# A change to a kernel

A Trainium2 kernel in Tile for eight cores. Each change is traced through the code before it is run; then its result is given, and at the end why.

## The inputs

From the reference program:

~~~python
kernel_name = 'mk_macaron_d2_jaxref_r8_5faf2a'
~~~

The reference program's inputs, by name, type and shape, before any split over the cores:

~~~text
L0_attn_x: bfloat16 [4, 512, 128]
L0_attn_W_DQ: bfloat16 [128, 32]
L0_attn_W_UQ: bfloat16 [32, 128]
L0_attn_W_QR: bfloat16 [32, 64]
L0_attn_W_DKV: bfloat16 [128, 32]
L0_attn_W_UK: bfloat16 [32, 128]
L0_attn_W_UV: bfloat16 [32, 128]
L0_attn_W_KR: bfloat16 [128, 4]
L0_attn_W_O: bfloat16 [128, 128]
L0_ffn_router_w: bfloat16 [128, 8]
L0_ffn_expert_bias: bfloat16 [8]
L0_ffn_w1: bfloat16 [8, 128, 128]
L0_ffn_w2: bfloat16 [8, 128, 128]
L0_ffn_w3: bfloat16 [8, 128, 128]
L0_ffn_sw1: bfloat16 [128, 128]
L0_ffn_sw2: bfloat16 [128, 128]
L0_ffn_sw3: bfloat16 [128, 128]
L1_attn_gate_W: bfloat16 [1152, 128]
L1_attn_value_W: bfloat16 [128, 128]
L1_attn_gamma: bfloat16 [128]
L1_attn_beta: bfloat16 [128]
L1_ffn_W_in: bfloat16 [2040, 128]
L1_ffn_b_in: bfloat16 [2040]
L1_ffn_W_out: bfloat16 [128, 2040]
~~~

## The kernel

This version passes the check below. Parts that the changes do not touch are left out, as marked.

~~~python
import numpy as np
import ml_dtypes
import concourse.bass as bass
from concourse import mybir
F32 = mybir.dt.float32
BF16 = mybir.dt.bfloat16
I32 = mybir.dt.int32
ALU = mybir.AluOpType
ACTF = mybir.ActivationFunctionType
AX = mybir.AxisListType
GROUPS = [list(range(8))]
SHIFTS = (0, -32, -16, -4, -1, 1, 4, 16, 32)
BIG = float(2 ** 20)
SCALE = float(1.0 / np.sqrt(np.float32(12.0)))
HALO = 32
LIM = 76.0 ** 2
def input_shard_spec():
    return {"L0_attn_x": (("core_a", "core_b"), None, None)}
def _tables():
    inv = 10000.0 ** (-np.arange(0, 4, 2, dtype=np.float64) / 4)
    pos = np.arange(512, dtype=np.float64)
    ang = pos[:, None] * inv
# ... lines 23 to 34 left out
    for order in ((3, 0, 2, 1), (2, 1, 0, 0)):
        q = np.concatenate([blk(tq, k) for k in order[:2]], 1)
        k_ = np.concatenate([blk(tk, k) for k in order], 1)
        rope.append(np.tile(np.concatenate([q, k_], 1), (4, 1)))
# ... lines 39 to 43 left out
    def anc(n):
        out = []
        while n > 0:
            p = (n - 1) // 2
            out.append((p, (n - 1) % 2))
            n = p
        return out
# ... lines 51 to 64 left out
    sel = np.stack([np.tile([1.0, 0.0], (128, 1)), np.tile([0.0, 1.0], (128, 1))])
# ... lines 66 to 69 left out
        masks.append(np.concatenate([np.concatenate(r, 1) for r in lay], 1))
# ... lines 71 to 78 left out
def kernel(tc, ins, outs):
# ... lines 80 to 88 left out
    pid = nc.partition_id()
    hid = pid % 2
    V, A, G, PE = nc.vector, nc.scalar, nc.gpsimd, nc.tensor
    def nosync(later, earlier):
        tc.add_manual_dep(
            later.ins, earlier.ins.name,
            mybir.DependencyInfo(mybir.DependencyClass.NoSync, mybir.DependencyReason.DATA),
            reason="psum group order",
        )
# ... lines 98 to 102 left out
    ):
        def wt(shape, dt, name):
            return wp.tile(shape, dt, name=name)
        def bank(shape, dt, name):
            return bp.tile(shape, dt, name=name, tag="bk")
        def st(shape, dt, name, bufs=4):
            return sp.tile(shape, dt, name=name, tag=name.split("@")[0], bufs=bufs)
# ... lines 110 to 120 left out
        ident = const[:, 0:128]
# ... lines 122 to 132 left out
        def wload(t, n, e0):
            nc.sync.dma_start(out=t[:, e0:e0 + 4, :], in_=ins["L0_ffn_w" + n][e0:e0 + 4, :, :].rearrange("e d h -> d e h"))
# ... lines 135 to 180 left out
        gw = wt([128, 9, 128], BF16, "gw")
        vw = wt([128, 128], BF16, "vw")
        gam = wt([128, 128], BF16, "gam")
        bet = wt([128, 128], BF16, "bet")
        def late_loads():
            V.memset(gw[:, 0, 0:1], 0.0)
            g_ = nc.sync.dma_start(out=gw[:], in_=ins["L1_attn_gate_W"][:, :].rearrange("(n e) d -> e n d", n=9))
            for t, src in ((vw, ins["L1_attn_value_W"][:, :]), (gam, ins["L1_attn_gamma"][:].partition_broadcast(128)),
                           (bet, ins["L1_attn_beta"][:].partition_broadcast(128))):
                nosync(nc.sync.dma_start(out=t[:], in_=src), g_)
        rwh = wt([128, 8], BF16, "rwh")
        A.mul(rwh[:], rw[:], 0.5)
        hF = [wt([128, 128], BF16, "hF%d" % i) for i in range(4)]
# ... lines 194 to 204 left out
        def warm(n, after=None):
            ps = bank([128, 512], F32, "warm%d" % n_warm[0])
            n_warm[0] += 1
            for _ in range(n):
                m = PE.matmul(ps[:], lhsT=wz[:, 0:128], rhs=wz[:], start=True, stop=True)
                if after is not None:
                    nosync(m, after)
        warm(8)
        last = {}
        def ln_stats(x, name, s6=None):
            mv = st([128, 2], F32, "mv@" + name)
            rs = st([128, 1], F32, "rs@" + name)
            if s6 is None:
                s6 = st([128, 6], F32, "s6@" + name)
                V.bn_stats(s6[:], x)
            V.bn_aggr(mv[:], s6[:])
            V.tensor_scalar(rs[:], mv[:, 1:2], 1e-5, None, op0=ALU.add)
            last["pow"] = G.tensor_tensor(rs[:], rs[:], neghalf[:], op=ALU.pow)
            return mv, rs
        def dum(n, cols=256):
            ps = bank([128, 512], F32, "dum%d" % n_warm[0])
            n_warm[0] += 1
            for _ in range(n):
                PE.matmul(ps[:, 0:cols], lhsT=wz[:, 0:128], rhs=wz[:, 0:cols], start=True, stop=True)
        def ln_x(x, mv, name):
            xm = st([128, 128], BF16, "xm@" + name)
            V.tensor_scalar(xm[:], x, mv[:, 0:1], None, op0=ALU.subtract)
            return xm
        def ln_h(x, name, stats=None, xm=None):
            mv, rs = stats or ln_stats(x, name)
            xm = xm or ln_x(x, mv, name)
            dg = st([128, 128], BF16, "dg@" + name)
            V.tensor_scalar(dg[:], ident, rs[:], None, op0=ALU.mult)
            return xm, dg
        def ln_t(xd, name, dst=None, rows=128, dve=False):
            ps = bank([128, 128], F32, "hTp@" + name)
            PE.matmul(ps[0:rows, :], lhsT=xd[0][:, 0:rows], rhs=xd[1][:], start=True, stop=True)
            if dst is None:
                dst = st([128, 128], BF16, "hT@" + name)[:]
            last[name] = (V.tensor_copy if dve else A.copy)(dst[0:rows], ps[0:rows, :])
            return dst
        def ln_T(x, name, dst=None, prio=0, rows=128):
            with tc.high_priority(offset=prio):
                return ln_t(ln_h(x, name), name, dst, rows)
# ... lines 249 to 276 left out
        PEM = {mybir.EngineType.PE}
        PVM = {mybir.EngineType.PE, mybir.EngineType.DVE}
        PVA = {mybir.EngineType.PE, mybir.EngineType.DVE, mybir.EngineType.Activation}
        def acc(t, name):
            return ap.tile([128, 512], F32, name=name, tag="acc%d" % t)
        def keep(a, n, cols=256):
            for _ in range(n):
                PE.matmul(a[:, 512 - cols:512], lhsT=wz[:, 0:128], rhs=wz[:, 0:cols], start=False, stop=False, skip_group_check=True)
        def moe_pair(xs, hT2, name, xos, ln, order, k, kg, kl):
# ... lines 286 to 303 left out
            gg, sab = {}, {}
            def AB(t, e0, mid=None):
                nm = "%s%d%d" % (name, t, e0)
                aps = bank([128, 4, 128], F32, nm + "a")
# ... lines 308 to 317 left out
            def GG(t, e0):
                sa, bps = sab[t, e0]
                g = st([128, 4, 128], BF16, "gg4@%s%d%d" % (name, t, e0), 4)
                V.tensor_tensor(g[:], sa[:], bps[:], op=ALU.mult)
                gg[t, e0] = g
            def E8():
                ab = bank([128, 2, 256], F32, name + "ab8")
                PE.matmul(ab[:, 0, :], lhsT=w1[:, 8, :], rhs=hT2[:, :], start=True, stop=True)
                PE.matmul(ab[:, 1, :], lhsT=w3[:, 8, :], rhs=hT2[:, :], start=True, stop=True)
                sa = st([128, 256], BF16, "sa8@" + name, 2)
                A.activation(sa[:], ab[:, 0, :], ACTF.Silu)
                g = st([128, 256], BF16, "gg8@" + name, 2)
                V.tensor_tensor(g[:], sa[:], ab[:, 1, :], op=ALU.mult)
                return g
            def RW(t, e0, E=V):
                nm = "%s%d%d" % (name, t, e0)
                rp = bank([128, 4, 128], F32, nm + "r")
                for j in range(4):
                    PE.matmul(rp[:, j, :], lhsT=wgs[t][:, e0 + j:e0 + j + 1].to_broadcast([128, 128]), rhs=ident, start=True, stop=True)
                R = st([128, 4, 128], BF16, "R@" + nm, 4)
                A.copy(R[:], rp[:])
                g = gg[t, e0]
                return E.tensor_tensor(g[:], g[:], R[:], op=ALU.mult)
            def Y(t, e0):
                for j in range(4):
                    last["y"] = PE.matmul(y[t][:, 0:128], lhsT=gg[t, e0][:, j, :], rhs=w2[:, e0 + j, :], start=False, stop=(e0 == 4 and j == 3), skip_group_check=True)
# ... lines 344 to 362 left out
            Y(0, 4)
            V.scalar_tensor_tensor(xos[0], y[0][:, 0:128], 0.5, xs[0], op0=ALU.mult, op1=ALU.add)
            Y(1, 0)
            Y(1, 4)
            V.scalar_tensor_tensor(xos[1], y[1][:, 0:128], 0.5, xs[1], op0=ALU.mult, op1=ALU.add)
        def flat(a):
            return a.rearrange("p a d -> p (a d)")
        x0 = [flat(xall[:, bass.ds(3 - hid, 1), :]), flat(xall[:, bass.ds(hid, 1), :])]
        x1 = [wt([128, 128], F32, "x1_%d" % t) for t in range(2)]
        hT1 = wt([128, 256], BF16, "hT1")
        with tc.manual_schedule(engines=PVA):
            moe_pair(x0, hT1, "m1", [x1[t][:] for t in range(2)], "ln1", ((1, 0), (0, 4)), lambda: dum(3, 512), lambda: dum(1, 512), 0)
        nosync(G.tensor_copy(wuqp[:, :, 0:8], wuq[:].rearrange("p (h d) -> p h d", h=16)), last["rw"])
        qr_v = wqr[:].rearrange("p (h i e) -> p h i e", h=16, i=2)
        wq_v = wuqp[:, :, 8:24].rearrange("p h (i a e r) -> p h i a e r", i=2, a=2, e=2)
        for i in range(2):
            for r in range(2):
                nosync(G.tensor_copy(wq_v[:, :, i, :, :, r], qr_v[:, :, i, :].unsqueeze(2).to_broadcast([32, 16, 2, 2])), last["rw"])
        kr16 = wt([128, 2, 4, 2], BF16, "kr16")
        nosync(G.tensor_copy(kr16[:], wkr[:].rearrange("p (i e) -> p i e", i=2).unsqueeze(2).to_broadcast([128, 2, 4, 2])), last["rw"])
        G.tensor_copy(wk[:, :, 8:24], kr16[:].rearrange("p i m e -> p (i m e)").unsqueeze(1).to_broadcast([128, 16, 16]))
        nosync(G.memset(brow[0:8, 127:128], 1.0), last["rw"])
        wdT_ps = bank([32, 2, 128], BF16, "wdT_ps")
        PE.transpose(wdT_ps[:, 0, :], wdq[:], ident)
        PE.transpose(wdT_ps[:, 1, :], wdkv[:], ident)
        wdT = wt([32, 2, 128], BF16, "wdT")
        V.tensor_copy(wdT[:], wdT_ps[:])
# ... lines 390 to 393 left out
        wq = wt([128, 512], BF16, "wq")
        A.copy(wq[:], wq_ps[:])
        A.copy(wk[:, :, 0:8], wk_ps[:].rearrange("p (h c) -> p h c", h=16))
        wv_ps = bank([128, 128], F32, "wv_ps")
        PE.matmul(wv_ps[:], lhsT=wdT[:, 1, :], rhs=wuv[:], start=True, stop=True)
        wv = wt([128, 128], BF16, "wv")
        A.copy(wv[:], wv_ps[:])
        wk_f = wk[:].rearrange("p h c -> p (h c)")
        hT = wt([128, 256], BF16, "hTa")
        winT = wt([128, 2, 8, 128], BF16, "winT")
        woutT = wt([128, 2, 8, 128], BF16, "woutT")
        win2 = wt([128, 2, 8, 128], BF16, "win2")
        def wtr(kind, c, q, act=False, after=None):
            ps = bank([128, 4, 128], BF16, "wtr%s%d%d" % (kind, c, q))
            for p in range(4):
                o = 255 * (4 * q + p) + 127 * c
                m = PE.transpose(ps[:, p, :], win2[:, c, 4 * q + p, :] if kind == "i" else wout[:, o:o + 128], ident)
                if after is not None:
                    nosync(m, after)
            last["wtr"] = (A.copy if act else V.tensor_copy)((winT if kind == "i" else woutT)[:, c, 4 * q:4 * q + 4], ps[:])
        def w2sub(c):
            for q in range(4):
                G.tensor_tensor(win2[:, c, 2 * q:2 * q + 2, 0:127], win[:, c, 2 * q:2 * q + 2, 0:127],
                                win[:, c, 2 * q:2 * q + 2, 127:128].to_broadcast([128, 2, 127]), op=ALU.subtract)
        QT = wt([128, 4, 256], BF16, "QT")
        QD = wt([128, 4, 128], BF16, "QD")
        KT = wt([128, 4, 256], BF16, "KT")
        KP = wt([128, 4, 256], BF16, "KP")
        hP = wt([128, 256], BF16, "hP")
        def proj(dst, col, w, src, tab, name):
            ps = bank([128, 4, 128], F32, name)
            for g in range(4):
                PE.matmul(ps[:, g, :], lhsT=w[:, 128 * g:128 * g + 128], rhs=src, start=True, stop=True)
            return V.tensor_tensor(dst[:, :, col:col + 128], ps[:], tab.unsqueeze(1).to_broadcast([128, 4, 128]), op=ALU.mult)
        def vproj(src, kb0, name):
            ps = bank([128, 2, 128], F32, name)
            for j in range(2):
                PE.matmul(ps[:, j, :], lhsT=src[:, 128 * j:128 * j + 128], rhs=wv[:], start=True, stop=True)
            V.tensor_copy(vext[:, kb0:kb0 + 2, :, 0:8], ps[:].rearrange("p j (h d) -> p j h d", h=16))
        o0t = acc(0, "oacc0")
        o0 = o0t[:, 0:144].rearrange("p (h c) -> p h c", h=16)
        o1 = ap.tile([128, 2, 16, 9], F32, name="oacc1", tag="acc1")
        def S(K, kc, Q, qc, half, name):
            pss = [bank([128, 4, 128], F32, name + "%d" % (2 * half + i)) for i in range(2)]
            for g in range(4):
                for i in range(2):
                    r = 2 * half + i
                    PE.matmul(pss[i][:, g, :],
                              lhsT=K[32 * r:32 * r + 32, g, kc:kc + 128],
# ... lines 443 to 445 left out
            for i in range(2):
                pt = st([128, 4, 128], BF16, "pt@" + name + "%d" % (2 * half + i), 10)
                e_ = A.activation(pt[:], pss[i][:], ACTF.Exp, scale=SCALE)
                if "exp" not in last:
                    nosync(e_, pl)
                last["exp"] = e_
                pts.append(pt)
            return pts
        def PV(pts, half, o, kb):
            for i in range(2):
                for g in range(4):
                    h = 4 * g + 2 * half + i
                    PE.matmul(o[:, h, :], lhsT=pts[i][:, g, :], rhs=vext[:, kb, h, :], start=False, stop=False, skip_group_check=True)
        x1m = wt([128, 2, 128], F32, "x1m")
        sq = wt([128, 4, 768], BF16, "sq")
# ... lines 461 to 463 left out
        cnt = wt([1, 1], I32, "cnt")
        with tc.manual_schedule(engines={mybir.EngineType.PE, mybir.EngineType.DVE, mybir.EngineType.Pool}):
            def kp(t):
                proj(KT, 128 * t, wk_f, hT[:, 128 * t:128 * t + 128], rope[:, 256 + 128 * t:384 + 128 * t], "kp%d" % t)
            def qp(t):
                proj(QT, 128 * t, wq, hT[:, 128 * t:128 * t + 128], rope[:, 128 * t:128 * t + 128], "qp%d" % t)
            st0 = ln_stats(x1[0][:], "ln20")
            st1 = ln_stats(x1[1][:], "ln21")
            xd0 = ln_x(x1[0][:], st0[0], "ln20")
            xd1 = ln_x(x1[1][:], st1[0], "ln21")
            PE.matmul(o0t[:, 0:144], lhsT=zrow[:, 0:128], rhs=zrow[:, 0:144], start=True, stop=False, skip_group_check=True)
            PE.matmul(o1[:].rearrange("p a h c -> p (a h c)"), lhsT=zrow[:, 0:128], rhs=zrow[:], start=True, stop=False, skip_group_check=True)
            keep(o0t, 6)
            xd0 = ln_h(x1[0][:], "ln20", st0, xd0)
            ln_t(xd0, "ln20", hT[:, 0:128])
            xd1 = ln_h(x1[1][:], "ln21", st1, xd1)
            keep(o0t, 1)
            ln_t(xd1, "ln21", hT[:, 128:256])
            kp(0)
            qp(0)
            evs = [wt([128, 8, 128], BF16, "every%d" % t) for t in range(2)]
            with tc.collective(replica_groups=GROUPS, shared_outs=[e[:] for e in evs], sems=2) as cc:
                incs = [cc.remote_dma_broadcast_einops(evs[t][:], hT[:, 128 * t:128 * t + 128], remote_sem=cc.sems[t], repeat="R p f -> S p R f")
                        for t in range(2)]
                for t in range(2):
                    cc.wait_inc(cc.sems[t], incs[t], acquire=[evs[t][:]])
            pl = A.preload_act_table_set("exp_and_others")
            nosync(pl, last["ln21"])
            sh = (pid // 2) * 2 + 1 - hid
            ev = [e[:, bass.ds(sh, 1), :].rearrange("p a f -> p (a f)") for e in evs]
            es = wt([128, 2, 128], BF16, "es")
            kp(1)
            late_loads()
            keep(o0t, 3)
            def mask(E, pts):
                for pt in pts:
                    E.tensor_tensor(pt[:], pt[:], tri.unsqueeze(1).to_broadcast([128, 4, 128]), op=ALU.mult)
            def sqr(E, n, X, c):
                E.tensor_tensor(sq[:, :, n:n + 128], X[:, :, c:c + 128], X[:, :, c:c + 128], op=ALU.mult)
            ll0 = S(KT, 0, QT, 0, 0, "aLL")
            ll1 = S(KT, 0, QT, 0, 1, "aLL")
            qp(1)
            sqr(G, 256, KT, 0)
            G.tensor_copy(QD[:], QT[:, :, bass.ds(hid * 128, 128)])
            sqr(G, 384, KT, 128)
            sqr(G, 128, QT, 128)
            for t in range(2):
                for u_ in range(2):
                    slot = hid if t == u_ else 1 - hid
                    r_ = slice(64 * u_, 64 * u_ + 64)
                    G.tensor_copy(flat(x1m[:][r_, bass.ds(slot, 1), :]), x1[t][r_, :])
            ls0 = S(KT, 128, QT, 0, 0, "aLs")
            sqr(V, 0, QT, 0)
            vproj(hT, 0, "vp")
            for t in range(2):
                V.tensor_copy(es[:, t, :], ev[t])
            V.tensor_copy(hP[:, 0:128], flat(es[:, bass.ds(hid, 1), :]))
            V.tensor_copy(hP[:, 128:256], es[:, 1, :])
            mask(V, ll0)
# ... lines 523 to 532 left out
            PV(ls0, 0, o0, 1)
            V.tensor_tensor(sq[:, :, 512:768], KP[:], KP[:], op=ALU.mult)
            d0 = S(KP, 0, QD, 0, 0, "aD")
            PV(ll1, 1, o0, 0)
# ... lines 537 to 553 left out
            for k in range(2):
                PE.transpose(nT[:, k, :], nm[:, k, :], ident)
            V.tensor_reduce(hm[:], nT[:], axis=AX.X, op=ALU.max)
            V.tensor_tensor(hm[:, 0:1], hm[:, 0:1], hm[:, 1:2], op=ALU.mult)
            V.tensor_scalar(okf[:], hm[:, 0:1], LIM, None, op0=ALU.is_le)
            PV(d1, 1, o1[:, 1], 2)
# ... lines 560 to 565 left out
            for t in (1, 0):
                V.tensor_scalar(osb[t][:], o1[:, 1], sel[:, t:t + 1], None, op0=ALU.mult)
            on = wt([128, 2, 128], BF16, "on")
            tot = [st([128, 16, 9], F32, "tot@%d" % t, 2) for t in range(2)]
            rc = [st([128, 16, 1], F32, "rc@%d" % t) for t in range(2)]
            def fin(t, k):
                ot = o0 if t == 0 else o1[:, 0]
                if k == 0:
                    V.tensor_tensor(tot[t][:], osb[t][:], ot, op=ALU.add)
                elif k == 1:
                    V.reciprocal(rc[t][:], tot[t][:, :, 8:9])
                else:
                    V.tensor_tensor(on[:, t, :].rearrange("p (h d) -> p h d", h=16), tot[t][:, :, 0:8],
                                    rc[t][:].to_broadcast([128, 16, 8]), op=ALU.mult)
            fin(1, 0)
            fin(1, 1)
            PV(lp0, 0, o0, 3)
            bps_ = bank([128, 16], BF16, "bT_ps")
            PE.transpose(bps_[:], brow[:], ident[0:16, 0:16])
            A.copy(win2[:, :, :, 127], bps_[:].rearrange("p (c k) -> p c k", c=2))
            wtr("o", 0, 0, True)
            PV(lp1, 1, o0, 3)
# ... lines 588 to 591 left out
        flag = nc.values_load(cnt[0:1, 0:1], min_val=0, max_val=16)
        with tc.If(flag < 16, preferred_fallthrough_block=False):
            am = wt([128, 2, 512], BF16, "am")
            nc.sync.dma_start(out=am[:], in_=amask_d[:, :, :].rearrange("h p c -> (h p) c")[bass.ds(hid * 128, 128), :].rearrange("p (t c) -> p t c", t=2))
            QTf = QT[:].rearrange("p g c -> p (g c)")
            KTf = KT[:].rearrange("p g c -> p (g c)")
            KPf = KP[:].rearrange("p g c -> p (g c)")
            vf = vext[:].rearrange("p k h c -> p k (h c)")
            with tc.For_i(0, 4, 1) as gi:
                Qc = st([128, 256], BF16, "fQ@", 1)
                Kc = st([128, 512], BF16, "fK@", 1)
                vc = st([128, 4, 36], BF16, "fV@", 1)
                oc = st([128, 2, 32], BF16, "fO@", 1)
                V.tensor_copy(Qc[:], QTf[:, bass.ds(gi * 256, 256)])
                V.tensor_copy(Kc[:, 0:256], KTf[:, bass.ds(gi * 256, 256)])
                V.tensor_copy(Kc[:, 256:512], KPf[:, bass.ds(gi * 256, 256)])
                V.tensor_copy(vc[:], vf[:, :, bass.ds(gi * 36, 36)])
                for t in range(2):
                    for r in range(4):
                        nmn = "%d_%d" % (t, r)
                        ps = bank([128, 512], F32, "fs" + nmn)
                        PE.matmul(ps[:], lhsT=Qc[32 * r:32 * r + 32, 128 * t:128 * t + 128], rhs=Kc[32 * r:32 * r + 32, :], start=True, stop=True)
                        scr = st([128, 512], F32, "fsc@" + nmn, 2)
                        V.tensor_scalar(scr[:], ps[:], -80.0, 80.0, op0=ALU.max, op1=ALU.min)
                        V.tensor_tensor(scr[:], scr[:], am[:, t, :], op=ALU.add)
                        fm = st([128, 2], F32, "fm@" + nmn, 2)
                        V.tensor_reduce(fm[:, 0:1], scr[:], axis=AX.X, op=ALU.max)
                        V.tensor_scalar(fm[:, 0:1], fm[:, 0:1], -SCALE, None, op0=ALU.mult)
                        fp = st([128, 512], BF16, "fp@" + nmn, 2)
                        A.activation(fp[:], scr[:], ACTF.Exp, bias=fm[:, 0:1], scale=SCALE, accum_out=fm[:, 1:2])
                        V.reciprocal(fm[:, 1:2], fm[:, 1:2])
                        tp = bank([128, 4, 128], BF16, "ft" + nmn)
                        for k in range(4):
                            PE.transpose(tp[:, k, :], fp[:, 128 * k:128 * k + 128], ident)
                        fpT = st([128, 4, 128], BF16, "fpT@" + nmn, 2)
                        V.tensor_copy(fpT[:], tp[:])
                        fo = bank([128, 8], F32, "fo" + nmn)
                        for k in range(4):
                            PE.matmul(fo[:], lhsT=fpT[:, k, :], rhs=vc[:, k, 9 * r:9 * r + 8], start=(k == 0), stop=(k == 3))
                        V.tensor_scalar(oc[:, t, 8 * r:8 * r + 8], fo[:], fm[:, 1:2], None, op0=ALU.mult)
                V.tensor_copy(on[:, :, bass.ds(gi * 32, 32)], oc[:])
        x2 = wt([128, 2, 128], F32, "x2")
        gwT = wt([128, 9, 128], BF16, "gwT")
        vwT = wt([128, 128], BF16, "vwT")
        with tc.manual_schedule(engines={mybir.EngineType.PE, mybir.EngineType.Activation}):
            oT_ps = bank([128, 2, 128], F32, "oT_ps")
            oT = wt([128, 256], BF16, "oT")
            pr = bank([128, 2, 128], F32, "pr")
            for t in (1, 0):
                tp_ = PE.matmul(oT_ps[:].rearrange("p s c -> p (s c)"), lhsT=on[:, t, :], rhs=perm[:, t, :], start=(t == 1), stop=(t == 0))
                if t == 1:
                    nosync(A.preload_act_table_set("silu_and_others"), tp_)
            wtr("i", 0, 0, True)
            for t in range(2):
                V.tensor_copy(oT[:, 128 * t:128 * t + 128], oT_ps[:, t, :])
            dum(1, 128)
            for t in range(2):
                PE.matmul(pr[:, t, :], lhsT=oT[:, 128 * t:128 * t + 128], rhs=wo[:], start=True, stop=True)
            for t in range(2):
                V.tensor_tensor(x2[:, t, :], pr[:, t, :], x1m[:, t, :], op=ALU.add)
            wtr("i", 0, 1, True)
            wtr("i", 1, 0, True)
            dum(2, 512)
            x3 = [wt([128, 128], F32, "x3_%d" % t) for t in range(2)]
            hT3 = wt([128, 256], BF16, "hT3")
        def m2_gate():
            dum(3, 512)
        def m2_fill():
            wtr("i", 1, 1, True)
            wtr("o", 1, 0, True)
            wtr("o", 0, 1, True)
            wtr("o", 1, 1, True)
        with tc.manual_schedule(engines=PVA):
            moe_pair([x2[:, t, :] for t in range(2)], hT3, "m2", [x3[t][:] for t in range(2)], "ln3", ((0, 4), (1, 0)), m2_fill, m2_gate, 1)
        def fff_pair(xs, name, hs, outs_, k0, stats=None):
            y = [acc(t, "%s_y%d" % (name, t)) for t in range(2)]
            hts, lg, act = {}, {}, {}
            def L(t, q, c):
                p = bank([128, 4, 128], F32, "%s%d%d%d" % (name, t, q, c))
                first = None
                for j in range(4):
                    m = PE.matmul(p[:, j, :], lhsT=winT[:, c, 4 * q + j, :], rhs=hts[t], start=(j == 0), stop=False, skip_group_check=True)
                    if first is None:
                        first = m
                    else:
                        nosync(m, first)
                lg[t, q, c] = p
            def D(t, q):
                dec = st([128, 4, 128], BF16, "dec@%s%d%d" % (name, t, q), 4)
                V.tensor_scalar(dec[:], lg[t, q, 0][:], 0.0, None, op0=ALU.is_gt)
                act[t, q] = st([128, 2, 4, 128], BF16, "act@%s%d%d" % (name, t, q), 4)
                return dec
            def P(t, q, c, dec):
                PE.matmul(lg[t, q, c][:], lhsT=(pathA, pathB)[c], rhs=dec[:], start=False, stop=True, skip_group_check=True)
                A.activation(act[t, q][:, c], lg[t, q, c][:], ACTF.Silu)
            def Y(t, q, c):
                for j in range(4):
                    PE.matmul(y[t][:, 0:128], lhsT=act[t, q][:, c, j, :], rhs=woutT[:, c, 4 * q + j, :],
                              start=(q == 0 and j == 0 and c == 0), stop=(q == 1 and j == 3 and c == 1), skip_group_check=True)
            def res(t):
                with tc.high_priority(offset=60):
                    V.scalar_tensor_tensor(outs_[t], y[t][:, 0:128], 0.5, xs[t], op0=ALU.mult, op1=ALU.add)
            dum(k0, 512)
            if stats is None:
                s0 = ln_stats(xs[0], name + "n0")
                xm0 = ln_x(xs[0], s0[0], name + "n0")
                s1 = ln_stats(xs[1], name + "n1")
                xd0 = ln_h(xs[0], name + "n0", s0, xm0)
                xd = [xd0, ln_h(xs[1], name + "n1", s1)]
            else:
                xd = stats
            with tc.high_priority(offset=60):
                hts[0] = ln_t(xd[0], name + "n0", hs[0][:], 127)
            dum(1, 256)
            L(0, 0, 0)
            L(0, 1, 0)
            d00 = D(0, 0)
            if callable(xd[1]):
                xd = (xd[0], xd[1]())
            d01 = D(0, 1)
            L(0, 0, 1)
            L(0, 1, 1)
            with tc.high_priority(offset=60):
                hts[1] = ln_t(xd[1], name + "n1", hs[1][:], 127)
            P(0, 0, 0, d00)
            P(0, 0, 1, d00)
            L(1, 0, 0)
            d10 = D(1, 0)
            P(0, 1, 0, d01)
            P(0, 1, 1, d01)
            L(1, 1, 0)
            d11 = D(1, 1)
            L(1, 0, 1)
            P(1, 0, 0, d10)
            P(1, 0, 1, d10)
            Y(0, 0, 0)
            Y(0, 0, 1)
            L(1, 1, 1)
            P(1, 1, 0, d11)
            P(1, 1, 1, d11)
            Y(0, 1, 0)
            Y(0, 1, 1)
            res(0)
            Y(1, 0, 0)
            Y(1, 0, 1)
            Y(1, 1, 0)
            Y(1, 1, 1)
            res(1)
        x4 = [wt([128, 128], F32, "x4_%d" % t) for t in range(2)]
        with tc.manual_schedule(engines=PVM):
            ylast = last["y"]
            for k, n in ((4, 4), (0, 4)):
                ps = bank([128, 4, 128], BF16, "gwTp%d" % k)
                for i in range(n):
                    nosync(PE.transpose(ps[:, i, :], gw[:, k + i, :], ident), ylast)
                A.copy(gwT[:, k:k + n], ps[:])
            ps = bank([128, 2, 128], BF16, "gvTp")
            PE.transpose(ps[:, 0, :], gw[:, 8, :], ident)
            PE.transpose(ps[:, 1, :], vw[:], ident)
            A.copy(gwT[:, 8, :], ps[:, 0, :])
            A.copy(vwT[:], ps[:, 1, :])
            fff_pair([x3[t][:] for t in range(2)], "f1", hF[0:2], [x4[t][:] for t in range(2)], 4)
        vx = wt([128, 256 + 2 * HALO], BF16, "vx")
        edge = wt([128, 2 * HALO], BF16, "edge")
        edges = wt([128, 8, 2 * HALO], BF16, "edges")
        ORDER = (1, 2, 3, 4, 5, 6, 7, 8)
        ths = []
        xb4 = []
        x5 = [wt([128, 128], F32, "x5_%d" % t) for t in range(2)]
        o = [acc(t, "go%d" % t) for t in range(2)]
        pgs = [wt([128, 9, 128], BF16, "pg%d" % t) for t in range(2)]
        base = [HALO, HALO + 128]
        hop = [192, -64]
        def vtok(t, s_):
            v0 = vx[:, base[t] + s_:base[t] + s_ + 64]
            return bass.AP(tensor=v0.tensor, offset=v0.offset, ap=[list(v0.ap[0]), [hop[t], 2], [1, 64]])
        def vsum(t, cs=None, first=True):
            if first:
                PE.matmul(o[t][:, 0:128], lhsT=wz[:, 0:128], rhs=wz[:, 0:128], start=True, stop=False, skip_group_check=True)
            for c, n in cs or [(c, n) for c in range(2) for n in range(9)]:
                if True:
                    c0 = base[t] + SHIFTS[n] + c * hop[t]
                    PE.matmul(o[t][64 * c:64 * c + 64, 0:128], lhsT=vx[:, c0:c0 + 64], rhs=halfI, start=False, stop=False, skip_group_check=True)
        def prod(t, n0):
            v0 = vx[:, base[t] + SHIFTS[n0]:base[t] + SHIFTS[n0] + 64]
            v2 = bass.AP(tensor=v0.tensor, offset=v0.offset, ap=[list(v0.ap[0]), [SHIFTS[n0 + 1] - SHIFTS[n0], 2], [hop[t], 2], [1, 64]])
            sl = slice(n0 - 1, n0 + 1)
            V.tensor_tensor(pgs[t][:, sl, :].rearrange("p s (c k) -> p s c k", c=2),
                            ths[t][:, sl, :].rearrange("p s (c k) -> p s c k", c=2), v2, op=ALU.mult)
        def half(n0, c):
            s0, ds_ = SHIFTS[n0], SHIFTS[n0 + 1] - SHIFTS[n0]
            v0 = vx[:, base[0] + s0 + c * hop[0]:base[0] + s0 + c * hop[0] + 64]
            v2 = bass.AP(tensor=v0.tensor, offset=v0.offset, ap=[list(v0.ap[0]), [ds_, 2], [1, 64]])
            V.tensor_tensor(pgs[0][:, n0 - 1:n0 + 1, 64 * c:64 * c + 64], ths[0][:, n0 - 1:n0 + 1, 64 * c:64 * c + 64], v2, op=ALU.mult)
        def psum(t, slots, last_=False):
            for i in slots:
                PE.matmul(o[t][:, 0:128], lhsT=pgs[t][:, i, :], rhs=halfI, start=False, stop=(last_ and i == slots[-1]), skip_group_check=True)
        def two(a):
            return a.rearrange("p (c k) -> p c k", c=2)
        hts = []
        def vproj5(t, hT):
            vps = bank([128, 128], F32, "vps%d" % t)
            PE.matmul(vps[:], lhsT=vwT[:], rhs=hT, start=True, stop=True)
            return vps
        def gates(t):
            hT = hts[t]
            th = wt([128, 9, 128], BF16, "gth%d" % t)
            ths.append(th)
            for q in range(2):
                gp = bank([128, 4, 128], F32, "gp%d%d" % (t, q))
                for j in range(4):
                    PE.matmul(gp[:, j, :], lhsT=gwT[:, ORDER[4 * q + j], :], rhs=hT, start=True, stop=True)
                A.activation(th[:, 4 * q:4 * q + 4, :], gp[:], ACTF.Tanh, scale=0.5)
            gp = bank([128, 128], F32, "gp%d2" % t)
            PE.matmul(gp[:], lhsT=gwT[:, 0, :], rhs=hT, start=True, stop=True)
            A.activation(th[:, 8, :], gp[:], ACTF.Tanh, scale=0.5)
            xb = wt([128, 128], F32, "xb4_%d" % t)
            G.tensor_tensor(xb[:], x4[t][:], bet[:], op=ALU.add)
            xb4.append(xb)
        def mid(t):
            V.tensor_tensor(two(pgs[t][:, 8, :]), two(ths[t][:, 8, :]), vtok(t, 0), op=ALU.mult)
        with tc.manual_schedule(engines=PVM):
            dum(1, 512)
            st0 = ln_stats(x4[0][:], "ln50")
            xm0 = ln_x(x4[0][:], st0[0], "ln50")
            s61 = st([128, 6], F32, "s6@ln51")
            V.bn_stats(s61[:], x4[1][:])
            xd0 = ln_h(x4[0][:], "ln50", st0, xm0)
            st1 = ln_stats(x4[1][:], "ln51", s61)
            xm1 = st([128, 128], BF16, "xm@ln51")
            V.tensor_scalar(xm1[:], x4[1][:], st1[0][:, 0:1], None, op0=ALU.subtract)
            hts.append(ln_t(xd0, "ln50"))
            vps = vproj5(0, hts[0])
            V.tensor_copy(edge[:, 0:HALO], vps[:, 0:HALO])
            V.tensor_copy(edge[:, HALO:2 * HALO], vps[:, 128 - HALO:128])
            V.tensor_copy(vtok(0, 0), two(vps[:]))
            with tc.collective(replica_groups=GROUPS, shared_outs=[edges[:]], sems=1) as cc:
                (recv,) = cc.sems
                inc = cc.remote_dma_broadcast_einops(edges[:], edge[:], remote_sem=recv, repeat="R p f -> S p R f")
                cc.wait_inc(recv, inc, acquire=[edges[:]])
            gates(0)
            dg1 = st([128, 128], BF16, "dg@ln51")
            V.tensor_scalar(dg1[:], ident, st1[1][:], None, op0=ALU.mult)
            dum(1, 256)
            hts.append(ln_t((xm1, dg1), "ln51", dve=True))
            dum(2, 128)
            vps = vproj5(1, hts[1])
            V.tensor_copy(vtok(1, 0), two(vps[:]))
            gates(1)
            mid(0)
            vsum(1)
            for n in (1, 3, 5, 7):
                prod(1, n)
            mid(1)
            psum(1, tuple(range(9)), True)
            ex_ = edges[:, bass.ds((pid // 2) * 2 + 1 - hid, 1), :].rearrange("p a f -> p (a f)")
            V.tensor_copy(vx[:, 0:HALO], ex_[:, HALO:2 * HALO])
            V.tensor_copy(vx[:, HALO + 256:2 * HALO + 256], ex_[:, 0:HALO])
            for n in (5, 7):
                half(n, 0)
            for n in (1, 3):
                half(n, 1)
            vsum(0)
            def sx(x, nm_):
                s6 = st([128, 6], F32, "s6@" + nm_)
                V.bn_stats(s6[:], x)
                return s6
            def ag(s6, nm_):
                mv = st([128, 2], F32, "mv@" + nm_)
                V.bn_aggr(mv[:], s6[:])
                return mv
            def rsq(mv, nm_):
                rs = st([128, 1], F32, "rs@" + nm_)
                V.tensor_scalar(rs[:], mv[:, 1:2], 1e-5, None, op0=ALU.add)
                G.tensor_tensor(rs[:], rs[:], neghalf[:], op=ALU.pow)
                return rs
            us = [st([128, 128], F32, "u@%d" % t, 2) for t in range(2)]
            def mku(t, mv):
                V.scalar_tensor_tensor(us[t][:], o[t][:, 0:128], mv[:, 0:1], gam[:], op0=ALU.subtract, op1=ALU.mult)
            def mkx(t, rs):
                V.scalar_tensor_tensor(x5[t][:], us[t][:], rs[:], xb4[t][:], op0=ALU.mult, op1=ALU.add)
            def mkm(t, mv):
                xm = st([128, 128], BF16, "xm@f2n%d" % t)
                V.tensor_scalar(xm[:], x5[t][:], mv[:, 0:1], None, op0=ALU.subtract)
                return xm
            def mkd(t, rs):
                dg = st([128, 128], BF16, "dg@f2n%d" % t)
                V.tensor_scalar(dg[:], ident, rs[:], None, op0=ALU.mult)
                return dg
            a1 = sx(o[1][:, 0:128], "lng1")
            half(1, 0)
            m1_ = ag(a1, "lng1")
            half(3, 0)
            r1 = rsq(m1_, "lng1")
            for n in (5, 7):
                half(n, 1)
            psum(0, (8, 0, 1, 2, 3, 4, 5, 6, 7), True)
            dum(8, 512)
            mku(1, m1_)
            a0 = sx(o[0][:, 0:128], "lng0")
            mkx(1, r1)
            m0 = ag(a0, "lng0")
            r0 = rsq(m0, "lng0")
            a1 = sx(x5[1][:], "f2n1")
            f1_ = ag(a1, "f2n1")
            r1 = rsq(f1_, "f2n1")
            mku(0, m0)
            xm1 = mkm(1, f1_)
            mkx(0, r0)
            dg1 = mkd(1, r1)
            a0 = sx(x5[0][:], "f2n0")
            f0 = ag(a0, "f2n0")
            r0 = rsq(f0, "f2n0")
            xm0 = mkm(0, f0)
        ress = [wt([128, 128], BF16, "res%d" % t) for t in range(2)]
        with tc.manual_schedule(engines=PVM):
            fff_pair([x5[t][:] for t in (1, 0)], "f2", hF[2:4], [ress[t][:] for t in (1, 0)], 0, ((xm1, dg1), lambda: (xm0, mkd(0, r0))))
        blk = ((3, -2), (0, 2))
        allr = [wt([64, 8, 2, 128], BF16, "allr%d" % t) for t in range(2)]
        with tc.collective(replica_groups=GROUPS, shared_outs=[a[:] for a in allr], sems=2) as cc:
            incs = {t: cc.remote_dma_broadcast_einops(allr[t][:], ress[t][:], remote_sem=cc.sems[t], repeat="R (q e) f -> S q R e f", sizes={"e": 2})
                    for t in (1, 0)}
            for t in (1, 0):
                cc.wait_inc(cc.sems[t], incs[t], acquire=[allr[t][:]])
        for t in (1, 0):
            for u_ in range(2):
                b0, bs = blk[u_ if t == 0 else 1 - u_]
                src = allr[t][32 * u_:32 * u_ + 32].rearrange("q (b h) e f -> q h b (e f)", h=2)
                o0_ = out[:, :, :]
                off = o0_.offset + (b0 * 128 + 64 * u_) * 128
                if bs > 0:
                    dst = bass.AP(tensor=o0_.tensor, offset=off, ap=[[256, 32], [bs * 16384, 8], [1, 256]])
                    nc.sync.dma_start(out=dst, in_=allr[t][32 * u_:32 * u_ + 32].rearrange("q r e f -> q r (e f)"))
                else:
                    for h in range(2):
                        dst = bass.AP(tensor=o0_.tensor, offset=off + h * bs * 16384, ap=[[256, 32], [65536, 4], [1, 256]])
                        (nc.scalar, nc.gpsimd)[h].dma_start(out=dst, in_=src[:, h])
~~~

## The check

Each version is built for the chip and then run in the instruction-level simulator with its race detector on. The run must end, and the outputs must be finite and agree with the reference within bounds. A version can fail by a data race, a semaphore race, a deadlock, NaN or inf, wrong values, a read of memory that it has not written, or a refusal by the build. The simulator fills memory that was never written with NaN and refuses most reads of bytes that still belong to an earlier tile. Tile gives a tile its slot at its first write; tiles of one tag take their slots in the order in which the code first writes them, while other ready work may be reordered; a deadlock over slots is found when the kernel is built.

## Change 1, to the kernel above

~~~diff
--- before.py
+++ after.py
@@ -663,7 +663,7 @@
             wtr("o", 1, 1, True)
         with tc.manual_schedule(engines=PVA):
             moe_pair([x2[:, t, :] for t in range(2)], hT3, "m2", [x3[t][:] for t in range(2)], "ln3", ((0, 4), (1, 0)), m2_fill, m2_gate, 1)
-        def fff_pair(xs, name, hs, outs_, k0, stats=None):
+        def fff_pair(xs, name, hs, outs_, k0, stats=None, hooks=None):
             y = [acc(t, "%s_y%d" % (name, t)) for t in range(2)]
             hts, lg, act = {}, {}, {}
             def L(t, q, c):
@@ -711,9 +711,12 @@
             d01 = D(0, 1)
             L(0, 0, 1)
             L(0, 1, 1)
+            if hooks is None:
+                P(0, 0, 0, d00)
             with tc.high_priority(offset=60):
                 hts[1] = ln_t(xd[1], name + "n1", hs[1][:], 127)
-            P(0, 0, 0, d00)
+            if hooks is not None:
+                P(0, 0, 0, d00)
             P(0, 0, 1, d00)
             L(1, 0, 0)
             d10 = D(1, 0)
@@ -721,36 +724,44 @@
             P(0, 1, 1, d01)
             L(1, 1, 0)
             d11 = D(1, 1)
-            L(1, 0, 1)
-            P(1, 0, 0, d10)
-            P(1, 0, 1, d10)
-            Y(0, 0, 0)
-            Y(0, 0, 1)
-            L(1, 1, 1)
-            P(1, 1, 0, d11)
-            P(1, 1, 1, d11)
-            Y(0, 1, 0)
-            Y(0, 1, 1)
-            res(0)
-            Y(1, 0, 0)
-            Y(1, 0, 1)
-            Y(1, 1, 0)
-            Y(1, 1, 1)
-            res(1)
+            if hooks is None:
+                L(1, 0, 1)
+                P(1, 0, 0, d10)
+                P(1, 0, 1, d10)
+                Y(0, 0, 0)
+                Y(0, 0, 1)
+                L(1, 1, 1)
+                P(1, 1, 0, d11)
+                P(1, 1, 1, d11)
+                Y(0, 1, 0)
+                Y(0, 1, 1)
+                res(0)
+                Y(1, 0, 0)
+                Y(1, 0, 1)
+                Y(1, 1, 0)
+                Y(1, 1, 1)
+                res(1)
+            else:
+                Y(0, 0, 0)
+                Y(0, 0, 1)
+                L(1, 0, 1)
+                Y(0, 1, 0)
+                Y(0, 1, 1)
+                res(0)
+                hooks[0]()
+                P(1, 0, 0, d10)
+                P(1, 0, 1, d10)
+                L(1, 1, 1)
+                P(1, 1, 0, d11)
+                P(1, 1, 1, d11)
+                Y(1, 0, 0)
+                Y(1, 0, 1)
+                hooks[1]()
+                Y(1, 1, 0)
+                Y(1, 1, 1)
+                hooks[2]()
+                res(1)
         x4 = [wt([128, 128], F32, "x4_%d" % t) for t in range(2)]
-        with tc.manual_schedule(engines=PVM):
-            ylast = last["y"]
-            for k, n in ((4, 4), (0, 4)):
-                ps = bank([128, 4, 128], BF16, "gwTp%d" % k)
-                for i in range(n):
-                    nosync(PE.transpose(ps[:, i, :], gw[:, k + i, :], ident), ylast)
-                A.copy(gwT[:, k:k + n], ps[:])
-            ps = bank([128, 2, 128], BF16, "gvTp")
-            PE.transpose(ps[:, 0, :], gw[:, 8, :], ident)
-            PE.transpose(ps[:, 1, :], vw[:], ident)
-            A.copy(gwT[:, 8, :], ps[:, 0, :])
-            A.copy(vwT[:], ps[:, 1, :])
-            fff_pair([x3[t][:] for t in range(2)], "f1", hF[0:2], [x4[t][:] for t in range(2)], 4)
         vx = wt([128, 256 + 2 * HALO], BF16, "vx")
         edge = wt([128, 2 * HALO], BF16, "edge")
         edges = wt([128, 8, 2 * HALO], BF16, "edges")
@@ -810,48 +821,68 @@
             xb4.append(xb)
         def mid(t):
             V.tensor_tensor(two(pgs[t][:, 8, :]), two(ths[t][:, 8, :]), vtok(t, 0), op=ALU.mult)
+        l5 = {}
+        def h0():
+            l5["st"] = ln_stats(x4[0][:], "ln50")
+            l5["xd"] = ln_h(x4[0][:], "ln50", l5["st"], ln_x(x4[0][:], l5["st"][0], "ln50"))
+        def h1():
+            hts.append(ln_t(l5["xd"], "ln50"))
+        def h2():
+            l5["vps"] = vproj5(0, hts[0])
+        INT = [(0, n) for n in (0, 5, 6, 7, 8)] + [(1, n) for n in (0, 1, 2, 3, 4)]
+        EDG = [(0, n) for n in (1, 2, 3, 4)] + [(1, n) for n in (5, 6, 7, 8)]
         with tc.manual_schedule(engines=PVM):
-            dum(1, 512)
-            st0 = ln_stats(x4[0][:], "ln50")
-            xm0 = ln_x(x4[0][:], st0[0], "ln50")
-            s61 = st([128, 6], F32, "s6@ln51")
-            V.bn_stats(s61[:], x4[1][:])
-            xd0 = ln_h(x4[0][:], "ln50", st0, xm0)
-            st1 = ln_stats(x4[1][:], "ln51", s61)
-            xm1 = st([128, 128], BF16, "xm@ln51")
-            V.tensor_scalar(xm1[:], x4[1][:], st1[0][:, 0:1], None, op0=ALU.subtract)
-            hts.append(ln_t(xd0, "ln50"))
-            vps = vproj5(0, hts[0])
+            ylast = last["y"]
+            for k, n in ((4, 4), (0, 4)):
+                ps = bank([128, 4, 128], BF16, "gwTp%d" % k)
+                for i in range(n):
+                    nosync(PE.transpose(ps[:, i, :], gw[:, k + i, :], ident), ylast)
+                A.copy(gwT[:, k:k + n], ps[:])
+            ps = bank([128, 2, 128], BF16, "gvTp")
+            PE.transpose(ps[:, 0, :], gw[:, 8, :], ident)
+            PE.transpose(ps[:, 1, :], vw[:], ident)
+            A.copy(gwT[:, 8, :], ps[:, 0, :])
+            A.copy(vwT[:], ps[:, 1, :])
+            fff_pair([x3[t][:] for t in range(2)], "f1", hF[0:2], [x4[t][:] for t in range(2)], 4, None, (h0, h1, h2))
+            vps = l5["vps"]
             V.tensor_copy(edge[:, 0:HALO], vps[:, 0:HALO])
             V.tensor_copy(edge[:, HALO:2 * HALO], vps[:, 128 - HALO:128])
-            V.tensor_copy(vtok(0, 0), two(vps[:]))
             with tc.collective(replica_groups=GROUPS, shared_outs=[edges[:]], sems=1) as cc:
                 (recv,) = cc.sems
                 inc = cc.remote_dma_broadcast_einops(edges[:], edge[:], remote_sem=recv, repeat="R p f -> S p R f")
                 cc.wait_inc(recv, inc, acquire=[edges[:]])
             gates(0)
-            dg1 = st([128, 128], BF16, "dg@ln51")
-            V.tensor_scalar(dg1[:], ident, st1[1][:], None, op0=ALU.mult)
+            s61 = st([128, 6], F32, "s6@ln51")
+            V.bn_stats(s61[:], x4[1][:])
+            V.tensor_copy(vtok(0, 0), two(vps[:]))
+            st1 = ln_stats(x4[1][:], "ln51", s61)
+            xm1 = ln_x(x4[1][:], st1[0], "ln51")
+            dum(1, 512)
+            vsum(0, INT)
+            dum(2, 512)
+            for n in (1, 3):
+                half(n, 1)
+            xd1 = ln_h(x4[1][:], "ln51", st1, xm1)
+            hts.append(ln_t(xd1, "ln51"))
             dum(1, 256)
-            hts.append(ln_t((xm1, dg1), "ln51", dve=True))
-            dum(2, 128)
             vps = vproj5(1, hts[1])
+            for n in (5, 7):
+                half(n, 0)
+            mid(0)
             V.tensor_copy(vtok(1, 0), two(vps[:]))
             gates(1)
-            mid(0)
             vsum(1)
-            for n in (1, 3, 5, 7):
-                prod(1, n)
-            mid(1)
-            psum(1, tuple(range(9)), True)
             ex_ = edges[:, bass.ds((pid // 2) * 2 + 1 - hid, 1), :].rearrange("p a f -> p (a f)")
             V.tensor_copy(vx[:, 0:HALO], ex_[:, HALO:2 * HALO])
             V.tensor_copy(vx[:, HALO + 256:2 * HALO + 256], ex_[:, 0:HALO])
+            for n in (1, 3):
+                half(n, 0)
             for n in (5, 7):
-                half(n, 0)
-            for n in (1, 3):
                 half(n, 1)
-            vsum(0)
+            vsum(0, EDG, False)
+            psum(0, (8, 0, 1, 2, 3, 4, 5, 6, 7), True)
+            prod(1, 1)
+            prod(1, 3)
             def sx(x, nm_):
                 s6 = st([128, 6], F32, "s6@" + nm_)
                 V.bn_stats(s6[:], x)
@@ -878,42 +909,41 @@
                 dg = st([128, 128], BF16, "dg@f2n%d" % t)
                 V.tensor_scalar(dg[:], ident, rs[:], None, op0=ALU.mult)
                 return dg
+            a0 = sx(o[0][:, 0:128], "lng0")
+            prod(1, 5)
+            m0 = ag(a0, "lng0")
+            prod(1, 7)
+            r0 = rsq(m0, "lng0")
+            mid(1)
+            psum(1, tuple(range(9)), True)
+            dum(6, 512)
+            mku(0, m0)
             a1 = sx(o[1][:, 0:128], "lng1")
-            half(1, 0)
+            mkx(0, r0)
             m1_ = ag(a1, "lng1")
-            half(3, 0)
             r1 = rsq(m1_, "lng1")
-            for n in (5, 7):
-                half(n, 1)
-            psum(0, (8, 0, 1, 2, 3, 4, 5, 6, 7), True)
-            dum(8, 512)
+            a0 = sx(x5[0][:], "f2n0")
+            f0 = ag(a0, "f2n0")
+            r0 = rsq(f0, "f2n0")
             mku(1, m1_)
-            a0 = sx(o[0][:, 0:128], "lng0")
+            xm0 = mkm(0, f0)
             mkx(1, r1)
-            m0 = ag(a0, "lng0")
-            r0 = rsq(m0, "lng0")
+            dg0 = mkd(0, r0)
             a1 = sx(x5[1][:], "f2n1")
             f1_ = ag(a1, "f2n1")
             r1 = rsq(f1_, "f2n1")
-            mku(0, m0)
             xm1 = mkm(1, f1_)
-            mkx(0, r0)
-            dg1 = mkd(1, r1)
-            a0 = sx(x5[0][:], "f2n0")
-            f0 = ag(a0, "f2n0")
-            r0 = rsq(f0, "f2n0")
-            xm0 = mkm(0, f0)
         ress = [wt([128, 128], BF16, "res%d" % t) for t in range(2)]
         with tc.manual_schedule(engines=PVM):
-            fff_pair([x5[t][:] for t in (1, 0)], "f2", hF[2:4], [ress[t][:] for t in (1, 0)], 0, ((xm1, dg1), lambda: (xm0, mkd(0, r0))))
+            fff_pair([x5[t][:] for t in (0, 1)], "f2", hF[2:4], [ress[t][:] for t in (0, 1)], 0, ((xm0, dg0), lambda: (xm1, mkd(1, r1))))
         blk = ((3, -2), (0, 2))
         allr = [wt([64, 8, 2, 128], BF16, "allr%d" % t) for t in range(2)]
         with tc.collective(replica_groups=GROUPS, shared_outs=[a[:] for a in allr], sems=2) as cc:
             incs = {t: cc.remote_dma_broadcast_einops(allr[t][:], ress[t][:], remote_sem=cc.sems[t], repeat="R (q e) f -> S q R e f", sizes={"e": 2})
-                    for t in (1, 0)}
-            for t in (1, 0):
+                    for t in (0, 1)}
+            for t in (0, 1):
                 cc.wait_inc(cc.sems[t], incs[t], acquire=[allr[t][:]])
-        for t in (1, 0):
+        for t in (0, 1):
             for u_ in range(2):
                 b0, bs = blk[u_ if t == 0 else 1 - u_]
                 src = allr[t][32 * u_:32 * u_ + 32].rearrange("q (b h) e f -> q h b (e f)", h=2)
~~~

### Trace

1. The hunks, in order.
- `fff_pair` gains `hooks=None`.
- `P(0, 0, 0, d00)` moves ahead of the second `ln_t` when there are no hooks.
- The tail of `fff_pair` splits. The hooked form issues `Y(0,…)` and `res(0)` early and calls three hooks. It touches "bk" banks, acc0, acc1 and the `act`/`dec` tags.
- The "f1" block moves below the gate helpers, into one schedule block with the gating code.
- New names are `l5`, `h0`, `h1`, `h2`, `INT` and `EDG`.
- The gating body is reordered. `vsum(0)` splits into `INT` (early) and `EDG` (late), and several `half` calls move. This touches `vx`, `pgs`, `ths`, `edge`, `edges` and acc0/acc1.
- The layernorm tail now takes tile 0 first, touching tags `s6`, `mv`, `rs`, `xm`, `dg`.
- The "f2" call, the final collective and the stores run t in (0, 1).

2. Do the four L banks per token tile still fit the hooked order? From hTp n0 on, first writes of "bk" run hTp n0, dum, L000, L010, L001, L011, hTp n1, L100, L110, L101, L111, hTp ln50, vps. `P(0,0,*)` precedes `L(1,0,0)`, and `P(0,1,*)` precedes `L(1,1,0)`, so L000/L001 and then L010/L011 have a reader queued before the new first writes. `L(1,1,1)` follows `P(1,0,*)`. The hooked order holds no more logit banks than the old one, which also kept L100, L110 and L101 open before `P(1,0,0)`. The bank count sits in an omitted line, but the demand does not grow. In the unhooked order, `P(0,0,0)` ahead of `ln_t` only needs `d00`, which `D(0, 0)` wrote earlier. No cycle appears.

3. Does the accumulation survive? `Y(0,0,0)` has `start=True` at q=0, j=0, c=0 and clears acc0 only. `Y(1,0,0)` does the same on acc1, which is another bank. `Y(0,1,1)` ends with stop, and `res(0)` reads afterwards. Each tile's order stays q=0 c=0, q=0 c=1, q=1 c=0, q=1 c=1. Within a logit bank, `L` writes before `P` adds. This closes.

4. Do the hooks read written data? `hooks[0]()` comes after `res(0)`, which writes `x4[0]`. `h0` makes stats, `xm` and `dg`; `h1` issues the matmul and the ScalarE copy into `hts[0]`; `h2` uses `hts[0]` and `vwT`. `vwT` comes from `A.copy(vwT[:], ps[:, 1, :])`, placed before `fff_pair`. The `hts` inside `fff_pair` is a local dictionary, while `h1` appends to the outer list `hts = []`, so the names do not clash. `bn_stats` on `x4[1]` is issued after `res(1)`. Closed.

5. The `vx` geometry needs real numbers. `HALO = 32`, the width is 320, `base = [32, 160]` and `hop = [192, -64]`. `vtok(0, 0)` starts at 32 with blocks 192 apart, so it writes columns 32..95 and 224..287. `vtok(1, 0)` starts at 160 with step -64, so it writes 160..223 and 96..159. The two edge copies write 0..31 and 288..319. Four writes cover the buffer, and `vx` is created by `wt` without a memset. Its creation is printed after every omitted region, so no omitted line can write it under that name.

6. What has been written when `vsum(0, INT)` is issued? The order is `V.tensor_copy(vtok(0, 0), two(vps[:]))`, `dum(1, 512)`, `vsum(0, INT)`, and only much later `V.tensor_copy(vtok(1, 0), two(vps[:]))`. At that point just 32..95 and 224..287 are filled. `INT` opens with (0, 0): c0 = 32, reading 32..95, which is written. Next is (0, 5): `SHIFTS[5]` is 1, c0 = 33, and `vx[:, c0:c0 + 64]` reads 33..96. Column 96 is the first column of tile 1's second block and has no writer yet.

7. Further trips confirm this. (0, 6), shift 4, reads 36..99. (0, 8), shift 32, reads 64..127, of which 96..127 are unwritten. (1, 0) reads 224..287, written. (1, 1), shift -32, has c0 = 32 - 32 + 192 = 192 and reads 192..255, of which 192..223 belong to tile 1's first block. The last, (1, 4), shift -1, reads 223..286, with column 223 unwritten. So eight of the ten matmuls touch unwritten columns. `INT` names the shifts that need no halo from the other core, but these still need the core's own second tile.

8. Could scheduling move the tile 1 write ahead? PE and DVE are both in `PVM`, so their order is as coded. The write also depends on `vproj5(1, hts[1])`, which is issued on PE after `vsum(0, INT)`. Moreover, the read comes first in program order, so the dependency tracked on `vx` is write-after-read: the copy waits for the matmuls. The read meets empty columns on every schedule.

9. Does DVE make the same mistake? `half(1, 1)` has s0 = -32 and ds = 16. Its start is 32 - 32 + 192 = 192, reading 192..255 and 208..271, before the tile 1 copy. `half(7, 0)` reads 48..111 and 64..127, also before it. `half(3, 1)` starts at 220 and `half(5, 0)` at 33, with the same flaw. `mid(0)` reads only `vtok(0, 0)` and is sound. The products in `pgs[0]` would be bad too.

10. The late part: `vsum(0, EDG, False)` follows both edge copies and the tile 1 copy, so its reads are sound. `first=False` keeps the group opened by `INT`; acc0 and acc1 are separate banks, so `vsum(1)` between them cannot clear tile 0's bits. `psum(0, …)` needs slots 0..8: the `half` calls cover 0..7 and `mid(0)` covers slot 8. The coverage is complete, though the early halves hold unwritten input.

11. The tail: `r0` is consumed by `mkx(0, r0)` before it is rebound to the f2n0 value, `r1` by `mkx(1, r1)` before its rebinding, and the lambda reads the final `r1` and `xm1`. Four `rs` tiles (lng0, lng1, f2n0, f2n1) fit bufs=4. `xs`, `ress` and the sends all use (0, 1) consistently, so `cc.sems[t]` still matches `allr[t]`. Nothing fails here.

12. The certain fault is the read of never-written `vx` columns, first met at the second matmul of `vsum(0, INT)`, column 96. A NaN report from the fill would be its consequence rather than a separate cause. No race accompanies it, because the tracked order puts the read before the write. The forecast is a failure by reading memory that has not been written, with a NaN report as the nearest alternative label.

Verdict before the run: it reads memory that it has not written, or goes out of bounds (chance of passing: 3 in 100).

### Result

The version read memory that it had not written, or went out of bounds.

~~~text
concourse.bass_interp.WorkerFailure: Worker process crashed during simulation: 1 (exit code 1), 2 (exit code 1), 3 (exit code 1), 4 (exit code 1), 5 (exit code 1), 6 (exit code 1), 7 (exit code 1), 8 (exit code 1)
Worker 1 raised RuntimeError: Attempt to read data for sbuf tensor vx_1343 (id: 218) accessed memory that's partially uninitialized
(The other workers' errors are in this exception's `raised`, and on stderr.)
~~~

## Trying a fix

Steps 6, 7 and 9 found this: the message's vx_1343 is the `vx` that `vsum(0, INT)` reads before `V.tensor_copy(vtok(1, 0), two(vps[:]))`; the four early `half` calls share the slip. The repair must place all these readers after that copy, since moving the copy earlier lacks `hts[1]`.

~~~diff
--- before.py
+++ after.py
@@ -859,17 +859,17 @@
             xm1 = ln_x(x4[1][:], st1[0], "ln51")
             dum(1, 512)
-            vsum(0, INT)
             dum(2, 512)
-            for n in (1, 3):
-                half(n, 1)
             xd1 = ln_h(x4[1][:], "ln51", st1, xm1)
             hts.append(ln_t(xd1, "ln51"))
             dum(1, 256)
             vps = vproj5(1, hts[1])
-            for n in (5, 7):
-                half(n, 0)
             mid(0)
             V.tensor_copy(vtok(1, 0), two(vps[:]))
             gates(1)
+            vsum(0, INT)
+            for n in (1, 3):
+                half(n, 1)
+            for n in (5, 7):
+                half(n, 0)
             vsum(1)
             ex_ = edges[:, bass.ds((pid // 2) * 2 + 1 - hid, 1), :].rearrange("p a f -> p (a f)")
~~~

Both tile copies now precede every early reader, which stays within columns 32..287, so no halo is needed there. `vsum(0, INT)` still opens acc0's group before `EDG`, and all slots of `pgs[0]` are filled before `psum(0, …)`. No "bk" tile is added or reordered, so a slot deadlock is unlikely. The remaining risk is a fault in the reordered tail or the final exchange, which the crash kept from running; it weighs little. Chance of passing: 88 in 100.

The patched version passed the check.

The pass confirms that the order after both `vtok` copies suffices in the simulator; the patched version was not run on a chip. It cures the fault and moves more than it must: two of the ten `INT` matmuls, (0, 0) and (1, 0), read tile 0's columns alone and could have stayed early. "precede every early reader" is false of `mid(0)`, which still precedes the tile 1 copy, harmlessly. No further place needs mending.

## Why change 1 failed

The rule, from the check's description, is that a version can fail by a read of memory that it has not written; here the matmuls of `vsum(0, INT)` and the early `half` calls may not cover such bytes. Before the change, each `half` call and the whole of `vsum(0)` came after both `vtok` copies, and that order protected them.

A chip run is not shown. By the code it would be harmed: the sums and `pgs[0]` products would take leftover bytes and are not recomputed later.

The trace in hindsight. Steps 5 to 7 decided it. Recounting gives the same column ranges and eight of ten bad matmuls, and all four early `half` calls are bad, as in step 9. One count in step 12 is off: `vsum` issues a `wz` matmul under `if first:`, so (0, 5) is the third matmul of `vsum(0, INT)`, not the second. Nor is "first met" pinned: DVE's `half(1, 1)` is unordered with that PE read, and the message names no instruction. The pass of the patched version supports the bank, accumulation and tail checks of steps 2, 3, 10 and 11 in the simulator, step 10's point about `vsum(1)` between the two `vsum(0)` calls included, because the patched version keeps that order. Step 2 leaned on a bank count in left-out lines, and said so.

To carry over. When shifted window reads of one shared buffer are moved earlier, compute each window's first and last column against the writes issued by then. A window that avoids the other core's halo may still reach into the core's own second tile.
